# A change to a kernel

A Trainium2 kernel in Tile for eight cores. Each change is traced through the code before it is run; then its result is given, and at the end why.

## The inputs

From the reference program:

~~~python
kernel_name = 'mk_adaln_ffn_d1_seqx_r8_f404a4'
~~~

The reference program's inputs, by name, type and shape, before any split over the cores:

~~~text
x: bfloat16 [128, 32, 512]
cond_128: bfloat16 [128, 128]
fside_S_0: bfloat16 [32]
L0_cond_weight: bfloat16 [32, 8, 9]
L0_cond_c_weight: bfloat16 [32, 128]
L0_ffn_w_gate: bfloat16 [1376, 512]
L0_ffn_w_up: bfloat16 [1376, 512]
L0_ffn_w_down: bfloat16 [512, 1376]
~~~

## The kernel

This version passes the check below.

~~~python
import concourse.bass as bass
import concourse.tile as tile
from concourse import mybir
from concourse.libnrt import PhysicalAddress, get_dma_mask_from_physical
from concourse.replica_groups import logical_to_physical_core_id
BF = mybir.dt.bfloat16
F16 = mybir.dt.float16
F32 = mybir.dt.float32
ALU = mybir.AluOpType
ACTF = mybir.ActivationFunctionType
ET = mybir.EngineType
X = mybir.AxisListType.X
MAGIC = 1536.0
NT = 4
PB = 1280
BLOCKED = (1, 2)
H = 512
INTER = 1376
PADI = 1408
CH = 43
CW = 8 * CH
KT = 11
KA = 6
CORES = ("core_a", "core_b", "hbm")
def input_shard_spec():
    return {
        "x": (CORES, None, None),
        "cond_128": (CORES, None),
        "L0_ffn_w_gate": (CORES, None),
        "L0_ffn_w_up": (CORES, None),
        "L0_ffn_w_down": (CORES, None),
    }
WAVES = [(t, lo, lo + 256) for t in range(3) for lo in (0, 256)]
QUADS = [(t, cb, hb) for t in (3,) for cb in range(2) for hb in range(2)]
NW = 2 + 2 * 4 + len(QUADS)
def kernel(tc, ins, outs):
    nc = tc.nc
    x, cond, fside = ins["x"], ins["cond_128"], ins["fside_S_0"]
    cw, ccw = ins["L0_cond_weight"], ins["L0_cond_c_weight"]
    wg, wu, wd = ins["L0_ffn_w_gate"], ins["L0_ffn_w_up"], ins["L0_ffn_w_down"]
    V, S, P, T = nc.vector, nc.scalar, nc.gpsimd, nc.tensor
    ov = outs[0][:, :, :].rearrange("(r t j) c l -> t (j c) r l", r=8, t=NT)
    with (
        tc.sbuf_pool(name="sb", bufs=1) as sb,
        tc.sbuf_pool(name="work", bufs=2) as wk,
        tc.psum_pool(name="ps", bufs=2) as ps,
    ):
        wl = [sb.tile([128, 8, 2 * 4 * CH], BF, name=f"wl{c}") for c in range(4)]
        wdl = sb.tile([128, 8, KT * 64], BF, name="wdl")
        rx = [sb.tile([128, 8, hi - lo], BF, name=f"rx{i}") for i, (_, lo, hi) in enumerate(WAVES)]
        rt = [sb.tile([128, 8, 256], BF, name=f"rt{t}{cb}") for t in (3,) for cb in range(2)]
        rq = [rt[cb][64 * hb : 64 * hb + 64] for t, cb, hb in QUADS]
        oq = [sb.tile([128, 128], BF, name=f"oq{t}{cb}{hb}") for t, cb, hb in QUADS]
        with (
            tc.collective(
                replica_groups=[list(range(8))],
                shared_outs=[*[w[:] for w in wl], wdl[:], *[r[:] for r in rx], *[r[:] for r in rt]],
                sems=2 + NW,
            ) as cc,
            tc.manual_schedule(engines={ET.PE, ET.DVE, ET.Activation, ET.SP, ET.Pool}),
        ):
            wraw = sb.tile([86, 4, H], BF, name="wraw")
            x3 = sb.tile([96, 16, 520], BF, name="x3")
            wdraw = sb.tile([64, INTER], BF, name="wdraw")
            xt = sb.tile([128, 3, H], BF, name="xt")
            xg = sb.tile([128, 2, 2, 128], BF, name="xg")
            cwr = sb.tile([32, 8, 9], BF, name="cwr")
            condr = sb.tile([16, 128], BF, name="condr")
            ccr = sb.tile([32, 128], BF, name="ccr")
            biasw = sb.tile([128, 32], BF, name="biasw")
            def load_w(eng, w, a, gu):
                eng.dma_start(wraw[:, 2 * gu + a, :], w[86 * a : 86 * a + 86, :])
            def load_x(eng, t, n0, n1):
                eng.dma_start(
                    x3[32 * t : 32 * t + 32, n0:n1, 4 - t : 516 - t],
                    x[n0:n1, :, :].rearrange("n c l -> c n l"),
                )
            idf = sb.tile([128, 128], F32, name="idf")
            gmask = sb.tile([32, 4], F32, name="gmask")
            dummy = sb.tile([128, 1], F32, name="dummy")
            ones = sb.tile([128, 4], BF, name="ones")
            idb = sb.tile([128, 128], BF, name="idb")
            idh = sb.tile([128, 128], F16, name="idh")
            zer = sb.tile([128, H], BF, name="zer")
            load_w(nc.sync, wg, 0, 0)
            load_w(nc.sync, wu, 0, 1)
            nc.sync.dma_start(cwr[:], cw[:, :, :])
            V.memset(zer[:], 0.0)
            for t in range(3):
                rows = slice(32 * t, 32 * t + 32)
                V.memset(x3[rows, :, 0 : 4 - t], 0.0)
                V.memset(x3[rows, :, 516 - t : 520], 0.0)
            V.memset(dummy[:], 0.0)
            V.memset(biasw[:], 0.0)
            V.memset(ones[:], 1.0)
            load_x(nc.sync, 0, 0, 4)
            load_x(nc.sync, 1, 0, 4)
            load_x(nc.sync, 2, 0, 4)
            for n0, n1 in ((4, 8), (8, 12), (12, 16)):
                for t in range(3):
                    load_x(nc.sync, t, n0, n1)
            S.activation(dummy[:], dummy[:], ACTF.Silu)
            P.memset(gmask[:], 1.0)
            P.memset(idf[:], 0.0)
            P.affine_select(
                out=gmask[:], in_=gmask[:], compare_op=ALU.is_ge, fill=0.0, base=0,
                pattern=[[-8, 4]], channel_multiplier=1,
            )
            P.affine_select(
                out=idf[:], in_=idf[:], compare_op=ALU.not_equal, fill=1.0, base=0,
                pattern=[[-1, 128]], channel_multiplier=1,
            )
            P.affine_select(
                out=gmask[:], in_=gmask[:], compare_op=ALU.is_ge, fill=0.0, base=7,
                pattern=[[8, 4]], channel_multiplier=-1,
            )
            nc.gpsimd.dma_start(condr[:], cond[:, :])
            nc.gpsimd.dma_start(ccr[:], ccw[:, :])
            nc.gpsimd.dma_start(biasw[0:1, :], fside[:].rearrange("(a c) -> a c", a=1))
            V.tensor_copy(idb[:], idf[:])
            V.tensor_copy(idh[:], idf[:])
            wam = sb.tile([86, 2, 2], F32, name="wam")
            wsc = sb.tile([86, 2, 2], F32, name="wsc")
            winv = sb.tile([86, 2, 2], F32, name="winv")
            wq16 = sb.tile([86, 4, H], F16, name="wq16")
            wq = sb.tile([86, 4, H], BF, name="wq")
            mine = sb.tile([128, 4, 2, 4, CH], BF, name="mine")
            def w_max(p, gu, eng=V):
                eng.tensor_reduce(
                    wam[:, p, gu : gu + 1], wraw[:, 2 * gu + p, :], axis=X, op=ALU.max, apply_absolute_value=True
                )
            def w_scale(p):
                V.tensor_scalar(wsc[:, p, :], wam[:, p, :], 1.0 / 127.0, 1e-8, op0=ALU.mult, op1=ALU.max)
                V.reciprocal(winv[:, p, :], wsc[:, p, :])
            def w_round(p, gu, eng):
                a = 2 * gu + p
                if eng is S:
                    S.activation(wq16[:, a, :], wraw[:, a, :], ACTF.Copy, bias=MAGIC, scale=winv[:, p, gu : gu + 1])
                else:
                    eng.tensor_scalar(
                        wq16[:, a, :], wraw[:, a, :], winv[:, p, gu : gu + 1], MAGIC, op0=ALU.mult, op1=ALU.add
                    )
            def w_dequant(p, gu, eng):
                a = 2 * gu + p
                eng.tensor_scalar(
                    wq[:, a, :], wq16[:, a, :], -MAGIC, wsc[:, p, gu : gu + 1], op0=ALU.add, op1=ALU.mult
                )
            pws = {}
            def w_transpose(p, gu):
                a = 2 * gu + p
                pw = ps.tile([128, 4, 86], BF, tag="tp", name="pw")
                for k in range(4):
                    T.transpose(pw[:, k, :], wq[:, a, 128 * k : 128 * k + 128], idb[0:86, 0:86])
                pws[p, gu] = pw
            def w_evac(p, gu, hf, copy):
                copy(mine[:, 2 * p + hf, gu, :, :], pws[p, gu][:, :, CH * hf : CH * hf + CH])
            def w_evac2(p, gu, copy):
                src = pws[p, gu][:].rearrange("p k (hf j) -> p hf k j", hf=2)
                copy(mine[:, 2 * p : 2 * p + 2, gu, :, :], src)
            def w_send(*cs):
                for c in cs:
                    cc.remote_dma_broadcast_einops(
                        wl[c][:], mine[:, c].rearrange("p g k j -> p (g k j)"),
                        remote_sem=cc.sems[c], local_sem=cc.sems[6], repeat="R p f -> S p R f",
                    )
                    cc.wait_inc(cc.sems[c], 16, acquire=[wl[c][:]])
            def w_send0(gu):
                cols = slice(4 * CH * gu, 4 * CH * gu + 4 * CH)
                cc.remote_dma_broadcast_einops(
                    wl[0][:, :, cols], mine[:, 0, gu].rearrange("p k j -> p (k j)"),
                    remote_sem=cc.sems[7 * gu], local_sem=cc.sems[6], repeat="R p f -> S p R f",
                )
                cc.wait_inc(cc.sems[7 * gu], 16, acquire=[wl[0][:, :, cols]])
            def keep_warm(n):
                warm = ps.tile([128, H], F32, tag="u", name="warm")
                for _ in range(n):
                    T.matmul(warm[:], zer[:, 0:128], zer[:], start=True, stop=True)
            w3 = sb.tile([96, 3, 32], BF, name="w3")
            wexp = sb.tile([32, 9, 4, 8], BF, name="wexp")
            ctT = sb.tile([128, 48], BF, name="ctT")
            ctx = sb.tile([128, NT], F32, name="ctx")
            p3s = []
            def conv_weights():
                V.tensor_tensor(
                    wexp[:],
                    cwr[:].rearrange("o c t -> o t c").unsqueeze(2).broadcast_to([32, 9, 4, 8]),
                    gmask[:].unsqueeze(1).unsqueeze(3).broadcast_to([32, 9, 4, 8]),
                    op=ALU.mult,
                )
                p3 = ps.tile([96, 3, 32], BF, tag="dn", name="p3")
                for m in range(3):
                    T.transpose(
                        p3[:, m, :], wexp[:, 3 * m : 3 * m + 3].rearrange("o t g c -> o (t g c)"), idb[0:32, 0:32]
                    )
                S.copy(w3[:], p3[:])
            pcs = []
            def context_t():
                pc = ps.tile([128, 48], BF, tag="tp", name="pc")
                T.transpose(pc[:, 0:16], condr[:], idb[0:16, 0:16])
                T.transpose(pc[:, 16:48], ccr[:], idb[0:32, 0:32])
                pcs.append(pc)
            def context_evac():
                S.copy(ctT[:], pcs[0][:])
            def context():
                pctx = ps.tile([128, NT], F32, tag="u", name="pctx")
                cview = ctT[:, 0:16].rearrange("d (t j) -> d j t", j=4)
                for j in range(4):
                    T.matmul(pctx[32 * j : 32 * j + 32, :], ctT[:, 16:48], cview[:, j, :], start=True, stop=False)
                    T.matmul(pctx[32 * j : 32 * j + 32, :], biasw[:], ones[:], start=False, stop=True)
                S.copy(ctx[:], pctx[:])
            xam = sb.tile([128, NT], F32, name="xam")
            sx = sb.tile([128, NT], F32, name="sx")
            epsx = sb.tile([128, NT], F32, name="epsx")
            xinv = sb.tile([128, NT], F32, name="xinv")
            xqT = [sb.tile([128, 4, 128], BF, name=f"xqT{t}") for t in range(NT)]
            xq = [sb.tile([128, H], F16, name=f"xq{t}") for t in range(NT)]
            xc = [sb.tile([128, H], F32, name=f"xc{t}") for t in range(NT)]
            pcvs, pxs = {}, {}
            def conv(t, lo=0, hi=3):
                if lo == 0:
                    pcvs[t] = ps.tile([128, H], F32, tag=("dn", "dn", "g", "dn")[t], name="pcv")
                pcv = pcvs[t]
                for m in range(lo, hi):
                    for j in range(4):
                        T.matmul(
                            pcv[32 * j : 32 * j + 32, :], w3[:, m, :], x3[:, 4 * t + j, 3 * m : 3 * m + 512],
                            start=(m == 0), stop=(m == 2),
                        )
            def x_bias(t):
                S.activation(xc[t][:], pcvs[t][:], ACTF.Identity, bias=ctx[:, t : t + 1])
            def x_max(t):
                V.tensor_reduce(xam[:, t : t + 1], xc[t][:], axis=X, op=ALU.max, apply_absolute_value=True)
            def x_scale(t):
                c1 = slice(t, t + 1)
                V.tensor_scalar(sx[:, c1], xam[:, c1], 1.0 / 127.0, 1e-8, op0=ALU.mult, op1=ALU.max)
            def x_recip(t):
                V.reciprocal(xinv[:, t : t + 1], sx[:, t : t + 1])
            def x_round(t, eng):
                eng.tensor_scalar(xq[t][:], xc[t][:], xinv[:, t : t + 1], MAGIC, op0=ALU.mult, op1=ALU.add)
            def x_round_half(t, i):
                c = slice(256 * i, 256 * i + 256)
                V.tensor_scalar(xq[t][:, c], xc[t][:, c], xinv[:, t : t + 1], MAGIC, op0=ALU.mult, op1=ALU.add)
            def x_transpose_half(t, i):
                px = ps.tile([128, 2, 128], F16, tag="tp", name="pxh")
                for k in range(2):
                    T.transpose(px[:, k, :], xq[t][:, 128 * (2 * i + k) : 128 * (2 * i + k) + 128], idh[:])
                S.activation(xqT[t][:, 2 * i : 2 * i + 2], px[:], ACTF.Copy, bias=-MAGIC)
            def x_transpose(t):
                px = ps.tile([128, 4, 128], F16, tag="tp", name="px")
                for k in range(4):
                    T.transpose(px[:, k, :], xq[t][:, 128 * k : 128 * k + 128], idh[:])
                pxs[t] = px
            def x_evac(t):
                S.activation(xqT[t][:, 0:2], pxs[t][:, 0:2], ACTF.Copy, bias=-MAGIC)
                S.activation(xqT[t][:, 2:4], pxs[t][:, 2:4], ACTF.Copy, bias=-MAGIC)
            dam = sb.tile([64, 1], F32, name="dam")
            dsc = sb.tile([64, 1], F32, name="dsc")
            dinv = sb.tile([64, 1], F32, name="dinv")
            dq16 = sb.tile([64, INTER], F16, name="dq16")
            dq = sb.tile([64, PADI], BF, name="dq")
            dmine = sb.tile([128, KT, 64], BF, name="dmine")
            dam4 = sb.tile([64, 4], F32, name="dam4")
            def d_max4(i):
                V.tensor_reduce(
                    dam4[:, i : i + 1], wdraw[:, CW * i : CW * i + CW], axis=X, op=ALU.max, apply_absolute_value=True
                )
            def d_max():
                V.tensor_reduce(dam[:], dam4[:], axis=X, op=ALU.max)
            def d_scale():
                V.tensor_scalar(dsc[:], dam[:], 1.0 / 127.0, 1e-8, op0=ALU.mult, op1=ALU.max)
                V.reciprocal(dinv[:], dsc[:])
            def d_quant():
                P.tensor_scalar(dq16[:], wdraw[:], dinv[:], MAGIC, op0=ALU.mult, op1=ALU.add)
                P.tensor_scalar(
                    dq[:, 0:INTER].rearrange("p (c r j) -> p c r j", c=4, r=8),
                    dq16[:].rearrange("p (r c j) -> p c r j", c=4, r=8),
                    -MAGIC, dsc[:], op0=ALU.add, op1=ALU.mult,
                )
            def d_send():
                pd = ps.tile([128, KT, 64], BF, tag="dn", name="pd")
                for k in range(KT):
                    T.transpose(pd[:, k, :], kcols(dq, k), idb[0:64, 0:64])
                S.copy(dmine[:], pd[:])
                cc.remote_dma_broadcast_einops(
                    wdl[:], dmine[:].rearrange("p k o -> p (k o)"), remote_sem=cc.sems[4], local_sem=cc.sems[6], repeat="R p f -> S p R f"
                )
                cc.wait_inc(cc.sems[4], 16, acquire=[wdl[:]])
            h = [sb.tile([128, PADI], F32, name=f"h{t}") for t in range(NT)]
            ham = sb.tile([128, NT, 4], F32, name="ham")
            pus, sgs = {}, {}
            def gu_g(c, t):
                wv = wl[c][:].rearrange("p r (g k j) -> p g k r j", g=2, k=4)
                pg = ps.tile([128, CW], F32, tag="g", name="pg")
                for k in range(4):
                    T.matmul(pg[:], xqT[t][:, k, :], wv[:, 0, k], start=(k == 0), stop=(k == 3))
                sg = wk.tile([128, CW], F32, name="sg")
                sgs[c, t] = (pg, sg)
            def gu_silu(c, t):
                pg, sg = sgs[c, t]
                S.activation(sg[:], pg[:], ACTF.Silu, scale=sx[:, t : t + 1])
            def gu_u(c, t, inside=None):
                wv = wl[c][:].rearrange("p r (g k j) -> p g k r j", g=2, k=4)
                pu = ps.tile([128, CW], F32, tag="u", name="pu")
                for k in range(4):
                    if k == 1 and inside:
                        inside()
                    T.matmul(pu[:], xqT[t][:, k, :], wv[:, 1, k], start=(k == 0), stop=(k == 3))
                pus[c, t] = pu
            def gu_mm(c, t):
                gu_g(c, t)
                gu_silu(c, t)
                gu_u(c, t)
            def gu_mul(c, t):
                V.tensor_tensor(h[t][:, CW * c : CW * c + CW], pus[c, t][:], sgs[c, t][1][:], op=ALU.mult)
            def gu_max(c, t):
                V.tensor_reduce(
                    ham[:, t, c : c + 1], h[t][:, CW * c : CW * c + CW], axis=X, op=ALU.max, apply_absolute_value=True
                )
            def gu(c, t):
                gu_mm(c, t)
                gu_mul(c, t)
                gu_max(c, t)
            hscq = sb.tile([128, 2], F32, name="hscq")
            def spread(t):
                for hb in range(2):
                    rows = slice(64 * hb, 64 * hb + 64)
                    for g in range(2):
                        P.tensor_tensor(
                            hscq[64 * g : 64 * g + 64, hb : hb + 1], hs[rows, t : t + 1], sx[rows, t : t + 1],
                            op=ALU.mult,
                        )
            hm = sb.tile([128, NT], F32, name="hm")
            hpre = sb.tile([128, NT], F32, name="hpre")
            hs = sb.tile([128, NT], F32, name="hs")
            hsc = sb.tile([128, NT], F32, name="hsc")
            hinv = sb.tile([128, NT], F32, name="hinv")
            hq = [wk.tile([128, PADI], F16, name="hq") for t in range(NT)]
            hT = {t: sb.tile([128, KT, 128], BF, name=f"hT{t}") for t in (0, 3)}
            hi = [wk.tile([128, PADI], BF, name="hi") for _ in BLOCKED]
            tb = [wk.tile([128, 4, 32, 12], BF, name="tb") for _ in BLOCKED]
            hD = {t: sb.tile([128, 4, 32, 12], BF, name=f"hD{t}") for t in BLOCKED}
            def kcols(ap, k):
                if k == KT - 1:
                    return ap[:, PB:PADI]
                lo = 256 * (k // 2) + k % 2
                return ap[:, lo : lo + 255 : 2]
            def lhs(t, k, b0=0, b1=4):
                if t not in BLOCKED:
                    return hT[t][:, k, 32 * b0 : 32 * b1]
                return hD[t][:].rearrange("p b j k -> p k (b j)")[:, k, 32 * b0 : 32 * b1]
            def h_sub(t):
                n = BLOCKED.index(t)
                V.tensor_scalar(hi[n][:], hq[t][:], MAGIC, 127.0, op0=ALU.subtract, op1=ALU.min)
            def h_blocks(t):
                n = BLOCKED.index(t)
                pairs = tb[n][:].bitcast(F32).rearrange("p q j m -> p m q j")
                V.transpose(pairs[:, 0:5], hi[n][:, 0:PB].bitcast(F32).rearrange("p (m q j) -> p m q j", m=5, q=4))
                V.transpose(tb[n][:, :, :, 10], hi[n][:, PB:PADI].rearrange("p (q j) -> p q j", q=4))
            def h_spread(t, copy, lo, hi):
                n = BLOCKED.index(t)
                for i in range(lo, hi):
                    b, q = i // 4, i % 4
                    to = hD[t][32 * q : 32 * q + 32, b].rearrange("i j k -> i (j k)")
                    frm = tb[n][32 * b : 32 * b + 32, q].rearrange("i j k -> i (j k)")
                    copy(to.bitcast(F32), frm.bitcast(F32))
            def h_pre(t):
                c1 = slice(t, t + 1)
                V.tensor_reduce(hm[:, c1], ham[:, t, 0:3], axis=X, op=ALU.max)
                V.tensor_scalar(hpre[:, c1], hm[:, c1], 1.0 / 127.0, epsx[:, c1], op0=ALU.mult, op1=ALU.max)
            def h_scale(t):
                c1 = slice(t, t + 1)
                V.tensor_scalar(hs[:, c1], ham[:, t, 3:4], 1.0 / 127.0, hpre[:, c1], op0=ALU.mult, op1=ALU.max)
                if t == NT - 1:
                    spread(t)
                V.reciprocal(hinv[:, c1], hs[:, c1])
            Q1, Q2 = 768, PADI
            def h_round(t):
                c1 = slice(t, t + 1)
                if t < NT - 1:
                    V.tensor_tensor(hsc[:, c1], hs[:, c1], sx[:, c1], op=ALU.mult)
                if t == 1:
                    half = PADI // 2
                    S.activation(hq[t][:, half:], h[t][:, half:], ACTF.Copy, bias=MAGIC, scale=hinv[:, c1])
                    P.tensor_scalar(hq[t][:, 0:half], h[t][:, 0:half], hinv[:, c1], MAGIC, op0=ALU.mult, op1=ALU.add)
                    return
                if t < NT - 1:
                    S.activation(hq[t][:, Q1:Q2], h[t][:, Q1:Q2], ACTF.Copy, bias=MAGIC, scale=hinv[:, c1])
                    V.tensor_scalar(hq[t][:, 0:Q1], h[t][:, 0:Q1], hinv[:, c1], MAGIC, op0=ALU.mult, op1=ALU.add)
                    return
                S.activation(hq[t][:, Q1:Q2], h[t][:, Q1:Q2], ACTF.Copy, bias=MAGIC, scale=hinv[:, c1])
                for a, b in ((0, 256), (256, Q1)):
                    V.tensor_scalar(hq[t][:, a:b], h[t][:, a:b], hinv[:, c1], MAGIC, op0=ALU.mult, op1=ALU.add)
            pts = {}
            def h_transpose(t):
                tags = ("tp", "tp")
                for i, (lo, hi) in enumerate(((0, KA), (KA, KT))):
                    pt = ps.tile([128, KA, 128], F16, tag=tags[i], name="pt")
                    for k in range(lo, hi):
                        T.transpose(pt[:, k - lo, :], kcols(hq[t], k), idh[:])
                    pts[t, i] = pt
            def h_evac_a(t):
                V.tensor_scalar(hT[t][:, 0:KA, :], pts[t, 0][:], MAGIC, 127.0, op0=ALU.subtract, op1=ALU.min)
            def h_evac_b(t):
                S.activation(hT[t][:, KA:KT, :], pts[t, 1][:, 0 : KT - KA, :], ACTF.Copy, bias=-MAGIC)
            PIECES = ((0, 1), (1, 3), (3, 6), (6, 9), (9, 11))
            def h_transpose_last(t):
                for i, (lo, hi) in enumerate(PIECES):
                    pt = ps.tile([128, hi - lo, 128], F16, tag=("tp", "tp", "u", "u", "g")[i], name="ptl")
                    for k in range(lo, hi):
                        T.transpose(pt[:, k - lo, :], kcols(hq[t], k), idh[:])
                    pts[t, i] = pt
            def h_evac_last(t):
                for i, (lo, hi) in enumerate(PIECES):
                    if i in (1, 2, 4):
                        V.tensor_scalar(hT[t][:, lo:hi, :], pts[t, i][:], MAGIC, 127.0, op0=ALU.subtract, op1=ALU.min)
                    else:
                        S.activation(hT[t][:, lo:hi, :], pts[t, i][:], ACTF.Copy, bias=-MAGIC)
            dv = wdl[:].rearrange("p r (k o) -> p k r o", k=KT)
            dns = {}
            def down_mm(w, lo, hi):
                t, base, end = WAVES[w]
                if lo == base:
                    dns[w] = ps.tile([128, end - base], F32, tag="dn", name="dn")
                for k in range(KT):
                    T.matmul(
                        dns[w][:, lo - base : hi - base], lhs(t, k), dv[:, k, lo // 64 : hi // 64, :],
                        start=(k == 0), stop=(k == KT - 1),
                    )
            def down(w):
                t, lo, hi = WAVES[w]
                down_mm(w, lo, hi)
                down_out(w)
            def down_out(w):
                t, lo, hi = WAVES[w]
                dn = dns[w]
                V.scalar_tensor_tensor(
                    rx[w][:, 0, :], dn[:], hsc[:, t : t + 1], xt[:, t, lo:hi], op0=ALU.mult, op1=ALU.add
                )
            def down_q(i):
                t, cb, hb = QUADS[i]
                dn = ps.tile([128, 128], F32, tag=("dn", "g")[i // 2], name="dnq")
                for k in range(KT):
                    for g in range(2):
                        o = 4 * cb + 2 * g
                        T.matmul(
                            dn[64 * g : 64 * g + 64, :], lhs(t, k, 2 * hb, 2 * hb + 2),
                            dv[:, k, o : o + 2, :], start=(k == 0), stop=(k == KT - 1),
                        )
                V.scalar_tensor_tensor(
                    oq[i][:], dn[:], hscq[:, hb : hb + 1], xg[:, cb, hb, :],
                    op0=ALU.mult, op1=ALU.add,
                )
                wave(
                    [(rq[i][:, :, 128 * g : 128 * g + 128], oq[i][64 * g : 64 * g + 64, :]) for g in range(2)],
                    rq[i], ov[t][64 * hb : 64 * hb + 64, :, 256 * cb : 256 * cb + 256],
                )
            def gather(w):
                t, lo, hi = WAVES[w]
                n = 128 if t == 0 else 64
                for p in range(0, 128, n):
                    land = rx[w][p : p + n, :, :]
                    wave([(land, land[:, 0, :])], land, ov[t][p : p + n, :, lo:hi])
            def wsem(w):
                return cc.sems[(0, 7, 1, 2, 3, 5)[w] if w < 6 else 2 + w]
            pending, sent_parts = [], []
            def wave(parts, land, dest):
                pending.append((len(sent_parts), parts, land, dest))
                sent_parts.append(len(parts))
            def flush():
                sent = cc.sems[6]
                last = pending[-1][0] == NW - 1
                for arm in tc.SwitchCoreId([ET.Pool, ET.SP], n=128):
                    rank = arm.logical % 8
                    base = arm.logical - rank
                    for w, parts, land, dest in pending:
                        sem = wsem(w)
                        if rank == 0:
                            if len(parts) > 1:
                                for to, frm in parts:
                                    P.tensor_copy(to[:, 0, :], frm)
                            total = 0
                            for r in range(1, 8):
                                ph = logical_to_physical_core_id(base + r)
                                total += get_dma_mask_from_physical(ph, int(arm)).bit_count()
                            cc.wait_inc(sem, total * len(parts), acquire=[land[:, 1:8, :]])
                            nc.sync.dma_start(dest, land)
                        else:
                            ph = logical_to_physical_core_id(base)
                            dst = PhysicalAddress.from_phys(ph)
                            mask = get_dma_mask_from_physical(int(arm), ph)
                            for to, frm in parts:
                                cc.remote_dma(
                                    to[:, rank, :], frm, remote_sem=sem, local_sem=sent,
                                    pid=dst.pnc, routing_id=dst.rid, dma_engine_mask=mask,
                                )
                    if rank and last:
                        cc.wait_inc(sent, sum(sent_parts) * mask.bit_count(), block_collective=True)
                pending.clear()
            keep_warm(7)
            w_max(0, 0)
            conv_weights()
            keep_warm(1)
            w_max(0, 1)
            w_scale(0)
            w_round(0, 0, V)
            w_round(0, 1, V)
            w_dequant(0, 0, V)
            w_dequant(0, 1, V)
            conv(0, 0, 1)
            context_t()
            context_evac()
            conv(0, 1, 3)
            context()
            x_bias(0)
            w_transpose(0, 0)
            w_evac(0, 0, 0, V.tensor_copy)
            w_send0(0)
            w_transpose(0, 1)
            w_evac(0, 1, 0, V.tensor_copy)
            w_send0(1)
            V.memset(wraw[:, 1:4:2, 0:2], 0.0)
            load_w(nc.sync, wg, 1, 0)
            load_w(nc.sync, wu, 1, 1)
            conv(1)
            x_max(0)
            w_evac(0, 0, 1, V.tensor_copy)
            x_bias(1)
            x_scale(0)
            w_evac(0, 1, 1, V.tensor_copy)
            w_send(1)
            nc.gpsimd.dma_start(wdraw[:], wd[:, :])
            conv(2)
            x_bias(2)
            x_recip(0)
            x_round(0, V)
            V.memset(xt[:, :, 0:2], 0.0)
            nc.sync.dma_start(xt[:], x[0:12, :, :].rearrange("(t j) c l -> (j c) t l", t=3))
            conv(3, 0, 2)
            x_max(1)
            x_transpose_half(0, 0)
            x_transpose_half(0, 1)
            conv(3, 2, 3)
            x_bias(3)
            x_scale(1)
            x_recip(1)
            x_round(1, V)
            x_max(2)
            x_scale(2)
            x_recip(2)
            gu_g(0, 0)
            x_max(3)
            x_round(2, P)
            x_scale(3)
            x_recip(3)
            x_round(3, P)
            x_transpose(1)
            x_evac(1)
            gu_silu(0, 0)
            gu_u(0, 0)
            w_max(1, 0)
            gu_mul(0, 0)
            w_max(1, 1)
            gu_g(0, 1)
            x_transpose(2)
            x_evac(2)
            gu_silu(0, 1)
            gu_u(0, 1)
            gu_max(0, 0)
            w_scale(1)
            gu_mul(0, 1)
            d_max4(0)
            w_round(1, 0, P)
            w_round(1, 1, P)
            w_dequant(1, 0, P)
            w_dequant(1, 1, P)
            V.memset(dq[:, INTER:PADI], 0.0)
            for t in range(NT):
                P.memset(h[t][:, INTER:PADI], 0.0)
            for b in tb:
                P.memset(b[:, :, :, 11:12], 0.0)
            gu_g(0, 2)
            x_transpose(3)
            x_evac(3)
            gu_silu(0, 2)
            gu_u(0, 2)
            gu_max(0, 1)
            gu_mul(0, 2)
            d_max4(1)
            gu_mm(0, 3)
            gu_max(0, 2)
            gu_mul(0, 3)
            gu_mm(1, 0)
            w_transpose(1, 0)
            w_transpose(1, 1)
            w_evac2(1, 0, V.tensor_copy)
            w_evac2(1, 1, V.tensor_copy)
            w_send(2, 3)
            d_max4(2)
            gu_mul(1, 0)
            gu_max(0, 3)
            d_max4(3)
            gu_mm(1, 1)
            gu_mul(1, 1)
            d_max()
            gu_max(1, 0)
            d_scale()
            d_quant()
            gu_mm(1, 2)
            gu_max(1, 1)
            gu_mul(1, 2)
            V.tensor_scalar(epsx[:], xinv[:], 1e-8, None, op0=ALU.mult)
            gu_mm(1, 3)
            gu_max(1, 2)
            gu_mul(1, 3)
            gu_mm(2, 0)
            gu_max(1, 3)
            gu_mul(2, 0)
            gu_max(2, 0)
            gu_g(3, 0)
            gu_silu(3, 0)
            gu_u(3, 0, inside=d_send)
            h_pre(0)
            gu_mul(3, 0)
            gu_max(3, 0)
            gu_mm(2, 1)
            h_scale(0)
            h_round(0)
            gu_mul(2, 1)
            gu_max(2, 1)
            gu_mm(3, 1)
            h_transpose(0)
            h_evac_a(0)
            h_evac_b(0)
            h_pre(1)
            gu_mul(3, 1)
            gu_max(3, 1)
            h_scale(1)
            for g in range(2):
                for cb in range(2):
                    lo = 256 * cb + 128 * g
                    nc.gpsimd.dma_start(
                        xg[64 * g : 64 * g + 64, cb],
                        x[12:16, :, lo : lo + 128].rearrange("(h j) c l -> (j c) h l", h=2),
                    )
            gu_mm(2, 2)
            h_round(1)
            gu_mul(2, 2)
            gu_max(2, 2)
            gu_mm(3, 2)
            h_sub(1)
            gu_mul(3, 2)
            h_pre(2)
            h_blocks(1)
            h_spread(1, P.tensor_copy, 0, 4)
            h_spread(1, S.copy, 8, 11)
            gu_max(3, 2)
            h_scale(2)
            down(0)
            h_round(2)
            cc.wait_inc(cc.sems[6], 6 * nc.gpsimd.remote_dma_broadcast_local_sem_inc, block_collective=True)
            gather(0)
            flush()
            h_spread(1, P.tensor_copy, 4, 8)
            h_spread(1, S.copy, 11, 16)
            down(1)
            h_sub(2)
            gather(1)
            flush()
            gu_mm(2, 3)
            h_blocks(2)
            h_spread(2, P.tensor_copy, 0, 5)
            gu_mul(2, 3)
            h_spread(2, V.tensor_copy, 13, 16)
            gu_g(3, 3)
            gu_silu(3, 3)
            gu_u(3, 3)
            h_spread(2, S.copy, 5, 13)
            down(2)
            gather(2)
            gu_mul(3, 3)
            gu_max(2, 3)
            down(3)
            gather(3)
            flush()
            h_pre(3)
            gu_max(3, 3)
            h_scale(3)
            down(4)
            gather(4)
            h_round(3)
            down(5)
            gather(5)
            h_transpose_last(3)
            h_evac_last(3)
            for i in range(4):
                down_q(i)
            flush()
~~~

## The check

Each version is built for the chip and then run in the instruction-level simulator with its race detector on. The run must end, and the outputs must be finite and agree with the reference within bounds. A version can fail by a data race, a semaphore race, a deadlock, NaN or inf, wrong values, a read of memory that it has not written, or a refusal by the build. The simulator fills memory that was never written with NaN and refuses most reads of bytes that still belong to an earlier tile. Tile gives a tile its slot at its first write; tiles of one tag take their slots in the order in which the code first writes them, while other ready work may be reordered; a deadlock over slots is found when the kernel is built.

## Change 1, to the kernel above

~~~diff
--- before.py
+++ after.py
@@ -55,7 +55,7 @@
             tc.collective(
                 replica_groups=[list(range(8))],
                 shared_outs=[*[w[:] for w in wl], wdl[:], *[r[:] for r in rx], *[r[:] for r in rt]],
-                sems=2 + NW,
+                sems=4 + NW,
             ) as cc,
             tc.manual_schedule(engines={ET.PE, ET.DVE, ET.Activation, ET.SP, ET.Pool}),
         ):
@@ -276,11 +276,19 @@
                     dq16[:].rearrange("p (r c j) -> p c r j", c=4, r=8),
                     -MAGIC, dsc[:], op0=ALU.add, op1=ALU.mult,
                 )
+            tbd = sb.tile([64, 4, 32, 12], BF, name="tbd")
+            def d_blocks():
+                pairs = tbd[:].bitcast(F32).rearrange("p q j m -> p m q j")
+                V.transpose(pairs[:, 0:5], dq[:, 0:PB].bitcast(F32).rearrange("p (m q j) -> p m q j", m=5, q=4))
+                V.transpose(tbd[:, :, :, 10], dq[:, PB:PADI].rearrange("p (q j) -> p q j", q=4))
+            def d_spread(copy, lo, hi):
+                for i in range(lo, hi):
+                    b, q = i // 4, i % 4
+                    copy(
+                        dmine[32 * q : 32 * q + 32, :, 32 * b : 32 * b + 32],
+                        tbd[32 * b : 32 * b + 32, q, :, 0:KT].rearrange("i j k -> i k j"),
+                    )
             def d_send():
-                pd = ps.tile([128, KT, 64], BF, tag="dn", name="pd")
-                for k in range(KT):
-                    T.transpose(pd[:, k, :], kcols(dq, k), idb[0:64, 0:64])
-                S.copy(dmine[:], pd[:])
                 cc.remote_dma_broadcast_einops(
                     wdl[:], dmine[:].rearrange("p k o -> p (k o)"), remote_sem=cc.sems[4], local_sem=cc.sems[6], repeat="R p f -> S p R f"
                 )
@@ -461,7 +469,7 @@
                     land = rx[w][p : p + n, :, :]
                     wave([(land, land[:, 0, :])], land, ov[t][p : p + n, :, lo:hi])
             def wsem(w):
-                return cc.sems[(0, 7, 1, 2, 3, 5)[w] if w < 6 else 2 + w]
+                return cc.sems[(0, 7, 1, 5)[w] if w < 4 else 4 + w]
             pending, sent_parts = [], []
             def wave(parts, land, dest):
                 pending.append((len(sent_parts), parts, land, dest))
@@ -597,28 +605,33 @@
             w_send(2, 3)
             d_max4(2)
             gu_mul(1, 0)
-            gu_max(0, 3)
             d_max4(3)
+            d_max()
+            d_scale()
+            d_quant()
             gu_mm(1, 1)
             gu_mul(1, 1)
-            d_max()
+            gu_max(0, 3)
             gu_max(1, 0)
-            d_scale()
-            d_quant()
             gu_mm(1, 2)
+            gu_mul(1, 2)
             gu_max(1, 1)
-            gu_mul(1, 2)
             V.tensor_scalar(epsx[:], xinv[:], 1e-8, None, op0=ALU.mult)
             gu_mm(1, 3)
+            gu_mul(1, 3)
+            d_blocks()
+            gu_g(2, 0)
+            gu_silu(2, 0)
+            d_spread(P.tensor_copy, 0, 3)
+            d_spread(S.copy, 3, 6)
+            d_spread(V.tensor_copy, 6, 8)
+            d_send()
+            gu_u(2, 0)
             gu_max(1, 2)
-            gu_mul(1, 3)
-            gu_mm(2, 0)
-            gu_max(1, 3)
             gu_mul(2, 0)
             gu_max(2, 0)
-            gu_g(3, 0)
-            gu_silu(3, 0)
-            gu_u(3, 0, inside=d_send)
+            gu_mm(3, 0)
+            gu_max(1, 3)
             h_pre(0)
             gu_mul(3, 0)
             gu_max(3, 0)
~~~

### Trace

1. The diff, hunk by hunk.
- `sems=2 + NW` becomes `sems=4 + NW`: collective semaphores only.
- `d_send` loses `pd` (PSUM tag `"dn"`), eleven PE transposes and one `S.copy(dmine[:], pd[:])`. New are `tbd` (SBUF `[64,4,32,12]` BF), `d_blocks` (two DVE transposes) and `d_spread` (block copies into `dmine`).
- `wsem`: the table shrinks to `(0, 7, 1, 5)` for `w < 4`, otherwise `4 + w`.
- Schedule: `d_max`, `d_scale`, `d_quant` move earlier; `gu_max(0,3)`, `gu_max(1,2)` and `gu_max(1,3)` move; `gu_mul(1,2)` and `gu_mul(1,3)` move ahead of maxima; `d_send` moves from inside `gu_u(3,0)` to between `gu_silu(2,0)` and `gu_u(2,0)`.

2. Semaphore indices. `len(QUADS)` is 4, so NW = 2 + 8 + 4 = 14 and the collective owns 18, indices 0 to 17. Waves: `gather(0)` and `gather(1)` give one each (n = 128), numbers 0 and 1. `gather(2)` to `gather(5)` give two each, 2 to 9. The quads give 10 to 13, so `NW - 1` = 13 is still last. New mapping: 0→0, 1→7, 2→1, 3→5, 4→8, 9→13, 13→17. The values are distinct, none is 4 or 6, and the highest index fits 18.

3. Can a wave's increment reach rank 0 while rank 0 has not finished its weight wait on the same semaphore? The reused ones are 0, 7 and 1, weight semaphores for `wl[0]` (two halves) and `wl[1]`. A remote rank sends a wave only after its `down`, which reads `wdl`, acquired by `cc.wait_inc(cc.sems[4], 16, ...)`. That count includes rank 0's broadcast, so what matters is what precedes that broadcast on rank 0.

4. Formerly the PE transposes in `gu_u(3,0, inside=d_send)` stood behind PE reads of `wl[3]`; that chain is gone. The new chain: the broadcast reads `dmine`, written in part by `d_spread(S.copy, 3, 6)`. Those stand on the Activation queue after `gu_silu(2, 0)`, which reads `pg` of `gu_g(2, 0)`. That matmul stands on PE after `gu_g` and `gu_u` of chunks 0 and 1, which read `wl[0]` both halves and `wl[1]`. The Trainium skill's PSUM page calls ScalarE's queue strict FIFO and says matmuls start and complete in program order. So the waits on 0, 7 and 1 are met before rank 0 broadcasts `wdl`. This holds wherever the acquire wait is placed, because PE is the only reader of `wl`.

5. Semaphores 2 and 3: `wl[3]` is first read in `gu_mm(3, 0)`, now after `d_send`, so reuse of 3 would be unsafe. The new table drops both 2 and 3. Semaphore 5 carried only old wave 5 and now only wave 3. The suspicion closes on `(0, 7, 1, 5)[w] if w < 4`.

6. Local semaphore 6: broadcasts are two from `w_send0`, one from `w_send(1)`, two from `w_send(2, 3)`, one from `d_send`: six, matching the `6 * nc.gpsimd.remote_dma_broadcast_local_sem_inc` wait.

7. The transposed values. Required, from the removed lines: `dmine[p,k,o]` = `kcols(dq,k)[o,p]`, that is dq[o, 256*(k//2) + 2p + k%2] for k < 10. In `d_blocks` the fp32 word (m,q,i) covers columns 256m + 2(32q+i) + {0,1}. After each 32×32 block transpose, tbd[32b+i, q, j, 2m+e] = dq[32b+j, 256m + 2(32q+i) + e]. With p = 32q+i, o = 32b+j, k = 2m+e this is the required element. Sample: b=1, q=2, i=3, j=4, k=7 gives dq[36, 768+134+1]; `kcols` gives p=67, 256*3+1+134, the same column 903.

8. The tail, k = 10: `tbd[:, :, :, 10]` receives dq[32b+j, 1280+32q+i], and `kcols(dq, 10)` is `PB:PADI`, giving 1280+p. Equal.

9. `d_spread` trips: 0..2 on Pool (b=0, q=0,1,2), 3..5 on Activation (b=0,q=3; b=1,q=0,1), 6..7 on DVE (b=1, q=2,3). Source `tbd[32b:32b+32, q, :, 0:11]` turned to `[32, 11, 32]` matches `dmine[32q:32q+32, :, 32b:32b+32]`. Eight blocks cover 128 × 11 × 64 exactly once.

10. Unwritten reads? `tbd[..., 11]` is written by nobody, but the copies stop at `0:KT` = 11 and the pair write covers 0 to 9. Here no copy takes the 12-wide row, unlike `h_spread`, so no memset is needed. In `dq`, columns 0:1376 come from `d_quant` and 1376:1408 from `V.memset(dq[:, INTER:PADI], 0.0)`, traced earlier. Both exist before `d_blocks`.

11. Operand legality: all new operands are in SBUF, so Pool's lack of PSUM access is not touched. Starts are at partitions 0, 32, 64 or 96, and dim 0 steps one row. The fp32 view of `dq` starts at byte 0 with 640 words; `tbd` rows of 24 bytes keep pairs 4-byte aligned. Each copy has one SBUF input, so the two-input quadrant hang does not arise. The transposes move 32×32 blocks, and 64 partitions make two.

12. Pool reading partitions that another engine wrote, or one Pool core's work followed by another's: `tbd` is written by DVE, and Tile inserts semaphores for that tracked RAW. The three engines write disjoint `dmine` blocks, and the broadcast reads the whole tile, so it depends on all eight copies.

13. Reordered reductions. `d_max4(0..3)` all precede `d_max`, then `d_scale`, then `d_quant`. `h_pre(0)` reads `ham[:, 0, 0:3]`: `gu_max(0,0)`, `(1,0)`, `(2,0)` are all earlier. `gu_max(0,3)` and `(1,3)` survive, before `h_pre(3)`; `(1,1)` and `(1,2)` precede their `h_pre`. Each `gu_mul` still precedes its `gu_max`, and `epsx` still precedes `h_pre(0)`.

14. Slot cycles? `sg`, `g` and `u` have two slots. `gu_silu(2,0)` takes the `sg` of (1,2), released by `gu_mul(1,2)`, now earlier on DVE. `gu_u(2,0)` takes the `u` of the same pair. `gu_mm(3,0)` takes those of (1,3), released by `gu_mul(1,3)`, before `d_blocks`. DVE may stall in `d_blocks` for Pool's `d_quant`, whose inputs `dsc` and `dinv` are earlier DVE work. Activation's spread waits on `d_blocks`, which needs nothing later. Tag `"dn"` merely loses `pd`: `pcv3` is followed by the wave tiles, and its reader `x_bias(3)` is long past. No cycle closes.

15. Across cores: Activation's copies wait on `wl[2]`, which needs every rank's `w_send(2, 3)`. Those stand before `d_quant` on every rank and need only weight rounding, so no rank waits for `wdl` first.

16. Space: `tbd` adds 4·32·12·2 = 3072 bytes per partition. The printed tiles sum to about 187 KB before it and 190.5 KB after, against about 212,800 usable bytes, far beyond the 5 KiB margin.

17. Weighing. No fault remains. The riskiest new access is the early `wdl` broadcast with semaphores 0, 7 and 1 still reused by waves. It is closed by the `S.copy` blocks standing after `gu_silu(2, 0)`, and by `wsem` no longer using 2 and 3. The forecast is a pass; the remaining doubt lies in how the race detector sees the cross-core chain.

Verdict before the run: it passes the check (chance of passing: 86 in 100).

### Result

The version passed the check.

## Why change 1 passed

A near version failed with a semaphore race:

~~~text
concourse.bass_interp.WorkerRaceCondition: Worker process crashed during simulation: 1 (exit code 1)
Worker 1 raised bass_rust.SemaphoreRace: core 3 (I-1133) increments semaphore 104:collective_3_88 from 16 to 32 and is ordered neither after PE (I-4021)'s wait for it >= 16 nor after core 5 (I-499) (incremented it to 2), core 7 (I-499) (incremented it to 4), core 1 (I-499) (incremented it to 6), core 0 (I-499) (incremented it to 8), core 6 (I-499) (incremented it to 10), core 4 (I-499) (incremented it to 12), core 3 (I-499) (incremented it to 14), core 2 (I-499) (incremented it to 16), which that wait counted: on hardware it may land first and be what that wait saw instead.
~~~

From that version to this one:

~~~diff
--- before.py
+++ after.py
@@ -56,5 +56,5 @@
                 replica_groups=[list(range(8))],
                 shared_outs=[*[w[:] for w in wl], wdl[:], *[r[:] for r in rx], *[r[:] for r in rt]],
-                sems=2 + NW,
+                sems=4 + NW,
             ) as cc,
             tc.manual_schedule(engines={ET.PE, ET.DVE, ET.Activation, ET.SP, ET.Pool}),
@@ -470,5 +470,5 @@
                     wave([(land, land[:, 0, :])], land, ov[t][p : p + n, :, lo:hi])
             def wsem(w):
-                return cc.sems[(0, 7, 1, 2, 3, 5)[w] if w < 6 else 2 + w]
+                return cc.sems[(0, 7, 1, 5)[w] if w < 4 else 4 + w]
             pending, sent_parts = [], []
             def wave(parts, land, dest):
~~~

The place where it could most easily have broken is `wsem`, where waves to rank 0 reuse weight semaphores. Facts settled for eight cores: by default `cc.wait_inc` itself holds no engine and makes this core's later reads and writes of the acquired buffers wait, and a remote increment that such a wait did not count is reported when it is ordered neither after the wait nor after the increments that the wait counted.

A peer sends a wave after its `down` has read `wdl`, so after all eight `wdl` broadcasts, rank 0's included. Originally rank 0's broadcast needed PE transposes inside `gu_u(3, 0, inside=d_send)`, behind `gu_g(3, 0)`'s read of `wl[3]`. After the change it needs the eight block copies on Pool, Activation and DVE, of which the `S.copy` blocks, behind `gu_silu(2, 0)`, reach furthest along PE's work. That still orders the first PE reads of `wl[0]`, `wl[1]` and `wl[2]`, but not of `wl[3]`.

The near version kept `(0, 7, 1, 2, 3, 5)`, so wave 4 used `cc.sems[3]`. The message fits: PE waits for `>= 16`, counting eight increments of 2, while core 3 adds 16, ordered neither after that wait nor after those increments. The name `collective_3_88` reads as index 3, and the code leaves no other pair: of the reused weight semaphores 0, 7, 1, 2 and 3 only the wait for `wl[3]`, first read in `gu_g(3, 0)`, is unordered, and wave 4 from `gather(3)` was the only wave on `cc.sems[3]`. `(0, 7, 1, 5)[w] if w < 4 else 4 + w` removes 2 and 3 from the waves, and `sems=4 + NW` = 18 supplies index 17. The deciding rule comes from the message; the order chain comes from the code.

On a chip. No chip run of this version is shown, and a pass in the simulator leaves that open.

The trace in hindsight. The forecast was right. Steps 3 to 5 decided it: step 5 said "reuse of 3 would be unsafe", which the near run bears out, and step 4 gives the chain covering 0, 7 and 1.

Step 15 is false in "need only weight rounding". `w_transpose(1, 0)` stands on PE after `gu_mm(1, 0)`, so `w_send(2, 3)` also follows reads of `wl[0]` and `wl[1]`, which need every rank's earlier broadcasts. None of these needs `wdl`, so its conclusion stands.

Recounted: 14 waves, 18 semaphores, six broadcasts, and 187,392 then 190,464 bytes before padding agree. The pass settles step 17's doubt about the detector and the cross-core chain.

To carry over. When a broadcast moves earlier, or loses the PE work it depended on, recheck each semaphore whose reuse relied on that broadcast coming after a local wait on it.
